# A change to a kernel

A Trainium2 kernel in raw Bass. Each change is traced through the code before it is run; then its result is given, and at the end why.

## The inputs

From the reference program:

~~~python
kernel_name = 'mk_adaln_d1_jaxref_r8_52db2d'
~~~

The reference program's inputs, by name, type and shape:

~~~text
L0_attn_x: float32 [8, 1024, 128]
L0_attn_Wq: float32 [128, 128]
L0_attn_Wk: float32 [128, 128]
L0_attn_Wv: float32 [128, 128]
L0_attn_Wbeta: float32 [128, 16]
L0_attn_b_beta: float32 [16]
L0_attn_Wo: float32 [128, 128]
L0_attn_b_o: float32 [128]
L0_attn_ln_g: float32 [128]
L0_attn_ln_b: float32 [128]
L0_ffn_ln_gamma: float32 [128]
L0_ffn_ln_beta: float32 [128]
L0_ffn_gate_w: float32 [8, 128]
L0_ffn_w1: float32 [8, 256, 128]
L0_ffn_w2: float32 [8, 128, 256]
L0_c: float32 [8, 128]
L0_wmod: float32 [128, 768]
~~~

## The kernel

This version passes the check below. Parts that the changes do not touch are left out, as marked.

~~~python
from contextlib import ExitStack
import concourse.bass as bass
from concourse import mybir
F32 = mybir.dt.float32
F32R = mybir.dt.float32r
U32 = mybir.dt.uint32
ALU = mybir.AluOpType
ACT = mybir.ActivationFunctionType
AX_X = mybir.AxisListType.X
P = 128
TILES = 4
TOK = TILES * P
EPS = 1e-5
GATE_FLOOR = 0.25
EXP_SQUARINGS = 2
SPLIT = (0, 1, 3, 4)
class Group:
    def __init__(self, b, k):
        self.b, self.k = b, k
    def __add__(self, n):
        return Group(self.b, self.k + n)
    def __sub__(self, n):
        return Group(self.b, self.k - n)
    @property
    def slot(self):
        return self.k % 2
    @property
    def number(self):
        return 2 * self.b + self.k
    @property
    def batch(self):
        return self.b + self.k // 2
def exists(group):
    return not isinstance(group.b, int) or group.number >= 0
def nth(group, per, n):
    return (2 * per) * group.b + (per * group.k + n)
def turn(group, by=16):
    return by * group.b + by * (group.k // 2 + 1)
def adaln_moe_kernel(nc, x, cT, wmod, wq, wk, wv, wbeta, b_beta, wo, vectors, gateT,
                     w1T, w2T, out):
    GROUPS = x.shape[0]
    BATCHES = cT.shape[1]
    HEADS = wbeta.shape[1]
    D = P // HEADS
    E = gateT.shape[1]
    assert GROUPS == 2 * BATCHES and E == 8
    with ExitStack() as ctx:
        def sb(name, shape, dt=F32):
            return ctx.enter_context(nc.sbuf_tensor(name, shape, dt))
        def psum(name, shape):
            return ctx.enter_context(nc.psum_tensor(name, shape, F32))
        def sem(name):
            return ctx.enter_context(nc.semaphore(name))
        up_ps = psum("up_ps", [P, 3, TOK])
        down_ps = psum("down_ps", [P, 2, TOK])
        ps0 = psum("ps0", [P, TOK])
        ps1 = psum("ps1", [P, TOK])
        ps2 = psum("ps2", [P, TOK])
        W2_SPLIT = max(SPLIT) + 1
        ident = sb("ident", [P, P])
        minus_half = sb("minus_half", [P, TILES])
# ... lines 62 to 73 left out
        Q, K, V, BETA, OUT = range(5)
# ... lines 75 to 95 left out
        row_cols = sb("row_cols", [P, BATCHES, 4])
        scale_h = sb("scale_h", [P, BATCHES])
        rows = sb("rows", [P, BATCHES, 4, P])
        SCALE_A, SHIFT_A, SCALE_B, SHIFT_B = range(4)
# ... lines 100 to 105 left out
        ln1_nmr = sb("ln1_nmr", [P, TILES])
        n1_tm = sb("n1_tm", [P, TOK])
        h_cm = sb("h_cm", [P, TOK])
        h_hi = sb("h_hi", [P, TOK], F32R)
        h_lo = sb("h_lo", [P, TOK], F32R)
        beta_tanh = sb("beta_tanh", [P, TOK])
        beta_cm = sb("beta_cm", [P, TOK])
        vsum_cm = sb("vsum_cm", [P, TOK])
        kv_cm = sb("kv_cm", [P, TOK])
        state_cm = sb("state_cm", [P, 2, TOK])
        o_cm = sb("o_cm", [P, TOK])
        o_hi = sb("o_hi", [P, TOK], F32R)
        o_lo = sb("o_lo", [P, TOK], F32R)
        z_cm = sb("z_cm", [P, TOK])
        xb_tm = sb("xb_tm", [P, 2, TOK])
        lnz_bn = sb("lnz_bn", [P, TILES, 6])
        lnz_mv = sb("lnz_mv", [P, TILES, 2])
        lnz_ve = sb("lnz_ve", [P, TILES])
        lnz_r = sb("lnz_r", [P, TILES])
        lnz_neg = sb("lnz_neg", [P, TILES])
        lnz_nmr = sb("lnz_nmr", [P, TILES])
        nz_tm = sb("nz_tm", [P, TOK])
        nza_tm = sb("nza_tm", [P, TOK])
        x2_tm = sb("x2_tm", [P, 4 * TOK])
# ... lines 130 to 177 left out
        consts = sem("consts")
# ... lines 179 to 181 left out
        mods_ps_done = sem("mods_ps_done")
        mod_cols_done = sem("mod_cols_done")
        half_b_beta_done = sem("half_b_beta_done")
        attn_split = sem("attn_split")
# ... lines 186 to 202 left out
        n1_done = sem("n1_done")
        n1_turned = sem("n1_turned")
        h_done = sem("h_done")
        h_hi_done = sem("h_hi_done")
        h_lo_done = sem("h_lo_done")
        beta_ps_done = sem("beta_ps_done")
        v_ps_done = sem("v_ps_done")
        k_ps_done = sem("k_ps_done")
        q_ps_done = sem("q_ps_done")
        beta_tanh_done = sem("beta_tanh_done")
        vsum_done = sem("vsum_done")
        beta_done = sem("beta_done")
        kv_done = sem("kv_done")
        scan_done = sem("scan_done")
        o_done = sem("o_done")
# ... lines 218 to 221 left out
        xb_done = sem("xb_done")
        z_turned = sem("z_turned")
        lnz_bn_done = sem("lnz_bn_done")
        lnz_mv_done = sem("lnz_mv_done")
        lnz_ve_done = sem("lnz_ve_done")
        lnz_r_done = sem("lnz_r_done")
        lnz_neg_done = sem("lnz_neg_done")
        lnz_nmr_done = sem("lnz_nmr_done")
        nz_done = sem("nz_done")
        nza_done = sem("nza_done")
        x2_done = sem("x2_done")
# ... lines 233 to 277 left out
        gated_turned = sem("gated_turned")
        out_done = sem("out_done")
        block = ctx.enter_context(nc.Block())
        def run(engine, slot):
            def step(experts, late, early):
                for s in range(E):
                    slot(s, experts, late, early)
            step(None, None, Group(0, 0))
            step(None, Group(0, 0), Group(0, 1))
            for k in range(2):
                step(Group(0, k), Group(0, k + 1), Group(0, k + 2))
            with engine.Fori(1, BATCHES - 2) as b:
                for k in range(2):
                    step(Group(b, k), Group(b, k + 1), Group(b, k + 2))
            for k in range(2):
                step(Group(BATCHES - 2, k), Group(BATCHES - 2, k + 1), Group(BATCHES - 2, k + 2))
            last = BATCHES - 1
            step(Group(last, 0), Group(last, 1), None)
            step(Group(last, 1), None, None)
        def tile(t):
            return slice(t * P, (t + 1) * P)
        def tiles_of(rows):
            return lambda t: rows[:, tile(t)]
        CHUNKS = 2 * E
        UP_BANK = [0, 1, 2] * 5 + [1]
        def chunk_before(c):
            for back in range(1, CHUNKS):
                if UP_BANK[(c - back) % CHUNKS] == UP_BANK[c]:
                    return (c - back) % CHUNKS, int(c < back)
        split_before = [sum(e < n for e in SPLIT) for n in range(E + 1)]
        NS = len(SPLIT)
        def first_of_all(g):
            return isinstance(g.b, int) and g.number == 0
        def has_next(g):
            return not (isinstance(g.b, int) and g.number + 1 >= GROUPS)
        def row_of(which, g, tiles=None):
            batch = g.batch
            if tiles is None:
                start = batch * (4 * P) + which * P
                flat = rows[:].rearrange("p b w c -> p (b w c)")
                return flat[:, start:start + P] if isinstance(start, int) else flat[:, bass.ds(start, P)]
            at = slice(batch, batch + 1) if isinstance(batch, int) else bass.ds(batch, 1)
            return rows[:, at, which, :].broadcast_to([P, TILES, P])
        def batch_col(cols_of_batches, g):
            batch = g.batch
            return cols_of_batches[:, batch:batch + 1] if isinstance(batch, int) \
                else cols_of_batches[:, bass.ds(batch, 1)]
        def x2_of(g, first=0, width=TOK):
            start = (g.batch % 2) * (2 * TOK) + (g.slot * TOK + first)
            return x2_tm[:, start:start + width] if isinstance(start, int) else x2_tm[:, bass.ds(start, width)]
        def settle(engine):
            engine.nop(nofuse=True)
        def by_tile(rows):
            return rows.rearrange("p (t c) -> p t c", t=TILES)
        def row_bank(b):
            return down_ps[:, b % 2, :]
        def gb_of(g):
            return batch_col(gates[:, 1, :], g)
        @block.sync
        def _(sp):
            def load_x(g):
                if exists(g - 2):
                    sp.wait_ge(n1_done, nth(g - 2, 1, 1))
                    settle(sp)
                    sp.wait_ge(xb_done, nth(g - 2, 1, 1))
                settle(sp)
                sp.dma_start(x_tm[:, g.slot, :], x[g.number]).then_inc(x_loaded[g.slot], 16)
# ... lines 345 to 355 left out
            def slot(s, experts, late, early):
                if s == 1 and early and has_next(early) and not first_of_all(early):
                    load_x(early + 1)
                if s == 0 and experts:
                    sp.wait_ge(comb_em_done, nth(experts, 1, 1))
                    settle(sp)
                    if exists(experts - 1):
                        sp.wait_ge(comb_spread, nth(experts - 1, E, E))
                        settle(sp)
                    sp.dma_start(comb_row[0:1, :], comb_em[:]).then_inc(row_loaded, 16)
                if s == 7 and experts and exists(experts - 1):
                    store(experts - 1)
            def store(g):
                sp.wait_ge(out_done, nth(g, 1, 1))
                settle(sp)
                sp.dma_start(out[g.number], out_tm[:, g.slot, :]).then_inc(stored[g.slot], 16)
# ... lines 372 to 376 left out
        def _(pool):
# ... lines 378 to 387 left out
            def rstd(g, mv, mv_done, ve, ve_done, r, r_done, r_used):
                pool.wait_ge(mv_done, nth(g, 1, 1))
                settle(pool)
                nc.gpsimd.tensor_scalar(ve[:], mv[:, :, 1], 1.0, EPS, ALU.mult, ALU.add).then_inc(ve_done, 1)
                pool.wait_ge(ve_done, nth(g, 1, 1))
                if exists(g - 1):
                    pool.wait_ge(r_used, nth(g - 1, 1, 1))
                nc.gpsimd.tensor_tensor(r[:], ve[:], minus_half[:], ALU.pow).then_inc(r_done, 1)
            def shift(g, mv, neg, neg_done, r, r_done, nmr, nmr_done):
                nc.gpsimd.tensor_scalar(neg[:], mv[:, :, 0], -1.0, 0.0, ALU.mult, ALU.add).then_inc(neg_done, 1)
                pool.wait_ge(neg_done, nth(g, 1, 1))
                settle(pool)
                pool.wait_ge(r_done, nth(g, 1, 1))
                nc.gpsimd.tensor_tensor(nmr[:], neg[:], r[:], ALU.mult).then_inc(nmr_done, 1)
            def ln1_scales(g):
                rstd(g, ln1_mv, ln1_mv_done, ln1_ve, ln1_ve_done, ln1_r, ln1_r_done, n1_done)
                shift(g, ln1_mv, ln1_neg, ln1_neg_done, ln1_r, ln1_r_done, ln1_nmr, ln1_nmr_done)
            def spread(g, e):
                if e == 0:
                    pool.wait_ge(row_loaded, nth(g, 16, 16))
                if e >= 4:
                    pool.wait_ge(scaled_done, nth(g, E, e - 3))
                elif exists(g - 1):
                    pool.wait_ge(scaled_done, nth(g - 1, E, e + 5))
                settle(pool)
                nc.gpsimd.partition_broadcast(comb_cm[:, e % 4, :], comb_row[0:1, e * TOK:(e + 1) * TOK], P)\
                    .then_inc(comb_spread, 1)
            def add_expert(g, e):
                pool.wait_ge(scaled_done, nth(g, E, e + 1))
                if e >= 2:
                    pool.wait_ge(sum_done, nth(g, E - 1, e - 1))
                nc.gpsimd.tensor_tensor(sum_cm[:, g.slot, :], sum_cm[:, g.slot, :], scaled_cm[:, e % 2, :], ALU.add)\
                    .then_inc(sum_done, 1)
            def slot(s, experts, late, early):
                if experts and s == 0 and exists(experts - 1):
                    add_expert(experts - 1, E - 1)
                if late:
                    if s == 0:
                        rstd(late, lnz_mv, lnz_mv_done, lnz_ve, lnz_ve_done, lnz_r, lnz_r_done, nz_done)
                        shift(late, lnz_mv, lnz_neg, lnz_neg_done, lnz_r, lnz_r_done, lnz_nmr, lnz_nmr_done)
                    if s == 2:
                        rstd(late, ln2_mv, ln2_mv_done, ln2_ve, ln2_ve_done, ln2_r, ln2_r_done, n2_done)
                        shift(late, ln2_mv, ln2_neg, ln2_neg_done, ln2_r, ln2_r_done, ln2_nmr, ln2_nmr_done)
                if early and s == 1:
                    pool.wait_ge(h_hi_done, nth(early, 1, 1))
                    if exists(early - 1):
                        pool.wait_ge(q_ps_done, nth(early - 1, 1, 1))
                    nc.gpsimd.tensor_tensor(h_lo[:], h_cm[:], h_hi[:].bitcast(F32), ALU.subtract)\
                        .then_inc(h_lo_done, 1)
                if experts:
                    if s == 0:
                        spread(experts, 0)
                    elif s == 1:
                        spread(experts, 1)
                        spread(experts, 2)
                    elif s < 7:
                        spread(experts, s + 1)
                    if s >= 2:
                        add_expert(experts, s - 1)
                if late and s == 4:
                    rstd(late, ln3_mv, ln3_mv_done, ln3_ve, ln3_ve_done, ln3_r, ln3_r_done, logits_scaled)
                if early:
                    if s == (7 if first_of_all(early) else 5):
                        if first_of_all(early):
                            pool.wait_ge(rows_done, 1)
                        elif first_of_all(early - 2):
                            pool.wait_ge(rows_done, BATCHES)
                        if exists(early - 2):
                            pool.wait_ge(x2_done, nth(early - 2, 1, 1))
                        settle(pool)
                        nc.gpsimd.tensor_tensor(by_tile(xb_tm[:, early.slot, :]), by_tile(x_tm[:, early.slot, :]),
                                                row_of(SHIFT_A, early, TILES), ALU.add).then_inc(xb_done, 1)
                    if s == 5 and first_of_all(early):
                        pool.wait_ge(w2_hi_done, 1)
                        nc.gpsimd.tensor_tensor(w2_lo[:], w2[:, 0:W2_SPLIT], w2_hi[:].bitcast(F32), ALU.subtract)\
                            .then_inc(w2_split, 1)
                    if s == 6 and has_next(early):
                        ln1_scales(early + 1)
            ln1_scales(Group(0, 0))
            run(pool, slot)
            add_expert(Group(BATCHES - 1, 1), E - 1)
        @block.scalar
        def _(act):
            act.dma_start(cols[:, 1:6], vectors).then_inc(s_weights["cols"], 16)
            act.dma_start(cols[:, 0:1], b_beta.rearrange("(h o) -> h o", o=1).broadcast_to([HEADS, D]))\
                .then_inc(s_weights["cols"], 16)
            act.dma_start(gate[:], gateT).then_inc(s_weights["gate"], 16)
            act.wait_ge(consts, 5)
            nc.scalar.activation(table_warm[:], minus_half[:], ACT.Gelu)
            act.wait_ge(s_weights["c"], 16)
            nc.scalar.activation(c_tanh[:], c_sb[:], ACT.Tanh, scale=0.5).then_inc(silu_tanh_done, 1)
            def first_norm(g):
                act.wait_ge(ln1_nmr_done, nth(g, 1, 1))
                if exists(g - 1):
                    act.wait_ge(n1_turned, nth(g - 1, 1, 1))
                normalize(n1_tm, tiles_of(x_tm[:, g.slot, :]), ln1_r, ln1_nmr, n1_done)
            def normalize(dst, src, r, nmr, done):
                for t in range(TILES):
                    ins = nc.scalar.activation(dst[:, tile(t)], src(t), ACT.Identity, scale=r[:, t:t + 1],
                                               bias=nmr[:, t:t + 1])
                ins.then_inc(done, 1)
            def gelu(g, e):
                for f in range(2):
                    c = 2 * e + f
                    act.wait_ge(up_done, nth(g, CHUNKS, c + 1))
                    if f == 0:
                        if e >= 2:
                            act.wait_ge(down_done, nth(g, E, e - 1))
                        elif exists(g - 1):
                            act.wait_ge(down_done, nth(g - 1, E, e + 7))
                    if e in SPLIT:
                        nc.scalar.activation(gelu_hi[:, e % 2, f, :], up_ps[:, UP_BANK[c], :], ACT.Gelu)\
                            .then_inc(gelu_hi_done, 1)
                    nc.scalar.activation(gelu_cm[:, e % 2, f, :], up_ps[:, UP_BANK[c], :], ACT.Gelu)\
                        .then_inc(gelu_done, 1)
            def gate_sum(g):
                act.wait_ge(sum_done, nth(g, E - 1, E - 1))
                if exists(g - 1):
                    act.wait_ge(gated_turned, nth(g - 1, 1, 1))
                settle(act)
                nc.scalar.activation(gated_cm[:], sum_cm[:, g.slot, :], ACT.Copy, scale=gb_of(g))\
                    .then_inc(gated_done, 1)
            def copy_rows(b):
                act.wait_ge(rows_ps_done, b + 1)
                nc.scalar.activation(rows[:, b].rearrange("p w c -> p (w c)"), row_bank(b), ACT.Copy)\
                    .then_inc(rows_done, 1)
            def slot(s, experts, late, early):
                if late and first_of_all(late) and s < BATCHES - 1:
                    copy_rows(s + 1)
                if s == 7 and late:
                    act.wait_ge(root_done, nth(late, 1, 1))
                    for n in range(EXP_SQUARINGS):
                        if n:
                            act.wait_ge(squared, nth(late, EXP_SQUARINGS, n))
                        elif exists(late - 1):
                            act.wait_ge(exp_sum_done, nth(late - 1, 1, 1))
                        nc.scalar.activation(powers[:, n + 1], powers[:, n], ACT.Square).then_inc(squared, 1)
                if experts and s == 0:
                    act.wait_ge(comb_turned, nth(experts, 1, 1))
                    if exists(experts - 1):
                        act.wait_ge(row_loaded, nth(experts - 1, 16, 16))
                    nc.scalar.activation(comb_em[:], ps2[0:E * TILES, 0:P], ACT.Copy).then_inc(comb_em_done, 1)
                if experts and s < 7:
                    gelu(experts, s + 1)
                if s == 7 and late:
                    gelu(late, 0)
                if late and s == 1:
                    act.wait_ge(lnz_nmr_done, nth(late, 1, 1))
                    if exists(late - 1):
                        act.wait_ge(nza_done, nth(late - 1, 1, 1))
                    normalize(nz_tm, tiles_of(ps0), lnz_r, lnz_nmr, nz_done)
                if late and s == 3:
                    act.wait_ge(ln2_nmr_done, nth(late, 1, 1))
                    if exists(late - 1):
                        act.wait_ge(n2c_done, nth(late - 1, 1, 1))
                    settle(act)
                    normalize(n2_tm, lambda t: x2_of(late, t * P, P), ln2_r, ln2_nmr, n2_done)
                if early and s == 7 and has_next(early):
                    first_norm(early + 1)
                if s == 5 and experts and exists(experts - 1):
                    gate_sum(experts - 1)
                if early:
                    if s == 0:
                        act.wait_ge(n1_turned, nth(early, 1, 1))
                        if first_of_all(early):
                            act.wait_ge(mod_cols_done, 1)
                        if exists(early - 1):
                            act.wait_ge(z_done, nth(early - 1, 1, 1))
                        settle(act)
                        nc.scalar.activation(h_cm[:], ps1[:], ACT.Identity, scale=batch_col(scale_h[:], early),
                                             bias=batch_col(mods[:, 0, :], early)).then_inc(h_done, 1)
                        act.wait_ge(h_done, nth(early, 1, 1))
                        if exists(early - 1):
                            act.wait_ge(q_ps_done, nth(early - 1, 1, 1))
                        nc.scalar.activation(h_hi[:], h_cm[:], ACT.Copy).then_inc(h_hi_done, 1)
                        if first_of_all(early):
                            act.wait_ge(s_weights["w1"], 16)
                            nc.scalar.activation(w1_hi[:], w1[:], ACT.Copy).then_inc(w1_hi_done, 1)
                    if s == 2:
                        act.wait_ge(beta_ps_done, nth(early, 1, 1))
                        if first_of_all(early):
                            act.wait_ge(half_b_beta_done, 1)
                        if exists(early - 1):
                            act.wait_ge(beta_done, nth(early - 1, 1, 1))
                        nc.scalar.activation(beta_tanh[:], ps1[:], ACT.Tanh, scale=0.5, bias=half_b_beta[:])\
                            .then_inc(beta_tanh_done, 1)
                        act.wait_ge(beta_tanh_done, nth(early, 1, 1))
                        if exists(early - 1):
                            act.wait_ge(scan_done, nth(early - 1, 1, 1))
                        nc.scalar.activation(beta_cm[:], beta_tanh[:], ACT.Identity, scale=0.5, bias=half[:])\
                            .then_inc(beta_done, 1)
                        act.wait_ge(v_ps_done, nth(early, 1, 1))
                        if exists(early - 1):
                            act.wait_ge(kv_done, nth(early - 1, 1, 1))
                        nc.scalar.activation(vsum_cm[:], ps0[:], ACT.Copy).then_inc(vsum_done, 1)
                        if first_of_all(early):
                            act.wait_ge(s_weights["w2"], 16)
                            nc.scalar.activation(w2_hi[:], w2[:, 0:W2_SPLIT], ACT.Copy).then_inc(w2_hi_done, 1)
                    if s == 5:
                        act.wait_ge(o_done, nth(early, 1, 1))
                        if exists(early - 1):
                            act.wait_ge(out_ps_done, nth(early - 1, 1, 1))
                        nc.scalar.activation(o_hi[:], o_cm[:], ACT.Copy).then_inc(o_hi_done, 1)
                        if first_of_all(early):
                            copy_rows(0)
                if late:
                    if s == 4:
                        act.wait_ge(h2_turned, nth(late, 1, 1))
                        if exists(late - 2):
                            act.wait_ge(up_done, nth(late - 2, CHUNKS, CHUNKS))
                        nc.scalar.activation(h2_hi[:, late.slot, :], ps2[:], ACT.Copy).then_inc(h2_hi_done, 1)
                    if s == 6:
                        act.wait_ge(below_done, nth(late, 1, 1))
                        if exists(late - 1):
                            act.wait_ge(root_done, nth(late - 1, 1, 1))
                        nc.scalar.activation(exp_tanh[:], below[:], ACT.Tanh, scale=0.5 / 2 ** EXP_SQUARINGS)\
                            .then_inc(exp_tanh_done, 1)
            first_norm(Group(0, 0))
            run(act, slot)
            gate_sum(Group(BATCHES - 1, 1))
        @block.vector
        def _(dve):
            done = [0]
            def then(ins):
                done[0] += 1
                ins.then_inc(setup_step, 1)
                dve.wait_ge(setup_step, done[0])
            def first_stats(g):
                dve.wait_ge(x_loaded[g.slot], turn(g))
                stats(g, tiles_of(x_tm[:, g.slot, :]), ln1_bn, ln1_bn_done, ln1_mv, ln1_mv_done, ln1_nmr_done)
            def stats(g, src, bn, bn_done, mv, mv_done, mv_used):
                settle(dve)
                for t in range(TILES):
                    ins = nc.vector.bn_stats(bn[:, t, :], src(t))
                ins.then_inc(bn_done, 1)
                dve.wait_ge(bn_done, nth(g, 1, 1))
                if exists(g - 1):
                    dve.wait_ge(mv_used, nth(g - 1, 1, 1))
                settle(dve)
                for t in range(TILES):
                    ins = nc.vector.bn_aggr(mv[:, t, :], bn[:, t, :])
                ins.then_inc(mv_done, 1)
            first_stats(Group(0, 0))
            dve.wait_ge(silu_tanh_done, 1)
            then(nc.vector.tensor_scalar(c_sig[:], c_tanh[:], 0.5, 0.5, ALU.mult, ALU.add))
# ... lines 633 to 635 left out
            def by_head(row):
                return row.rearrange("p (h d) -> p h d", h=HEADS)
            def repeated(row):
                return row.rearrange("p (h o) -> p h o", o=1).broadcast_to([P, HEADS, D])
            dve.wait_ge(s_weights["wbeta"], 16)
            nc.vector.tensor_copy(by_head(attn_w[:, BETA, :]), repeated(wbeta_sb[:]))
            dve.wait_ge(s_weights["wv"], 16)
            nc.vector.tensor_reduce(head_sums[:, 0, :], by_head(wv_sb[:]), AX_X, ALU.add)
            dve.wait_ge(mods_ps_done, 1)
            nc.vector.tensor_copy(mods[:, 0, :], ps0[:, 0:BATCHES])
            nc.vector.tensor_scalar(scale_h[:], ps0[:, BATCHES:2 * BATCHES], 1.0, None, ALU.add)\
                .then_inc(mod_cols_done, 1)
            dve.wait_ge(s_weights["wq"], 16)
            then(nc.vector.tensor_reduce(head_sums[:, 1, :], by_head(wq_sb[:]), AX_X, ALU.add))
# ... lines 650 to 673 left out
            def scale_expert(g, e):
                dve.wait_ge(down_done, nth(g, E, e + 1))
                dve.wait_ge(comb_spread, nth(g, E, e + 1))
                if e == 0:
                    if exists(g - 2):
                        dve.wait_ge(gated_done, nth(g - 2, 1, 1))
                    dst = sum_cm[:, g.slot, :]
                else:
                    if e >= 3:
                        dve.wait_ge(sum_done, nth(g, E - 1, e - 2))
                    elif exists(g - 1):
                        dve.wait_ge(sum_done, nth(g - 1, E - 1, 6 if e == 2 else 7))
                    dst = scaled_cm[:, e % 2, :]
                nc.vector.tensor_tensor(dst, down_ps[:, e % 2, :], comb_cm[:, e % 4, :], ALU.mult)\
                    .then_inc(scaled_done, 1)
            def gelu_low(g, e):
                dve.wait_ge(gelu_done, nth(g, CHUNKS, 2 * e + 2))
                dve.wait_ge(gelu_hi_done, nth(g, 2 * NS, 2 * split_before[e] + 2))
                nc.vector.tensor_tensor(gelu_lo[:, e % 2], gelu_cm[:, e % 2], gelu_hi[:, e % 2].bitcast(F32),
                                        ALU.subtract).then_inc(gelu_lo_done, 1)
            def add_residual(g):
                dve.wait_ge(gated_turned, nth(g, 1, 1))
                if exists(g - 2):
                    dve.wait_ge(stored[g.slot], turn(g - 2))
                nc.vector.tensor_tensor(out_tm[:, g.slot, :], ps0[:], x2_of(g), ALU.add)\
                    .then_inc(out_done, 1)
            def early_work(s, early):
                if s == 4:
                    dve.wait_ge(k_ps_done, nth(early, 1, 1))
                    dve.wait_ge(vsum_done, nth(early, 1, 1))
                    nc.vector.tensor_tensor(kv_cm[:], ps1[:], vsum_cm[:], ALU.mult).then_inc(kv_done, 1)
                    dve.wait_ge(beta_done, nth(early, 1, 1))
                    dve.wait_ge(kv_done, nth(early, 1, 1))
                    if exists(early - 2):
                        dve.wait_ge(o_done, nth(early - 2, 1, 1))
                    start = 0.0 if early.slot == 0 else state_cm[:, 0, TOK - 1:TOK]
                    nc.vector.tensor_tensor_scan(state_cm[:, early.slot, :], beta_cm[:], kv_cm[:], start,
                                                 ALU.mult, ALU.add).then_inc(scan_done, 1)
                    dve.wait_ge(scan_done, nth(early, 1, 1))
                    dve.wait_ge(q_ps_done, nth(early, 1, 1))
                    if exists(early - 1):
                        dve.wait_ge(o_lo_done, nth(early - 1, 1, 1))
                    nc.vector.tensor_tensor(o_cm[:], ps0[:], state_cm[:, early.slot, :], ALU.mult)\
                        .then_inc(o_done, 1)
                if s == 5:
                    dve.wait_ge(o_hi_done, nth(early, 1, 1))
                    nc.vector.tensor_tensor(o_lo[:], o_cm[:], o_hi[:].bitcast(F32), ALU.subtract)\
                        .then_inc(o_lo_done, 1)
                if s == 2 and first_of_all(early):
                    dve.wait_ge(w1_hi_done, 1)
                    nc.vector.tensor_tensor(w1_lo[:], w1[:], w1_hi[:].bitcast(F32), ALU.subtract)\
                        .then_inc(w1_split, 1)
                if s == 7:
                    dve.wait_ge(out_ps_done, nth(early, 1, 1))
                    if exists(early - 1):
                        dve.wait_ge(z_turned, nth(early - 1, 1, 1))
                    nc.vector.scalar_tensor_tensor(out=z_cm[:], in0=ps1[:], scalar=cols[:, 1:2], in1=h_cm[:],
                                                   op0=ALU.add, op1=ALU.add).then_inc(z_done, 1)
                if s == 7 and first_of_all(early):
                    dve.wait_ge(gate_ps_done, 1)
                    then(nc.vector.tensor_tensor(gate_mid[:], gate_gamma[:], ps2[:, 0:E], ALU.subtract))
                    nc.vector.tensor_copy(gate_bias[:], ps2[:, E:2 * E])
                    then(nc.vector.tensor_copy(gate_split_w[:, 0, :], gate_mid[:]))
                    nc.vector.tensor_tensor(gate_split_w[:, 1, :], gate_mid[:], gate_split_w[:, 0, :].bitcast(F32),
                                            ALU.subtract).then_inc(gate_split, 1)
            def late_work(s, late):
                if s == 0:
                    dve.wait_ge(z_turned, nth(late, 1, 1))
                    stats(late, tiles_of(ps0), lnz_bn, lnz_bn_done, lnz_mv, lnz_mv_done, lnz_nmr_done)
                if s == 1:
                    dve.wait_ge(nz_done, nth(late, 1, 1))
                    if not exists(late - 1):
                        dve.wait_ge(rows_done, 1)
                    elif first_of_all(late - 1):
                        dve.wait_ge(rows_done, BATCHES)
                    nc.vector.tensor_tensor(by_tile(nza_tm[:]), by_tile(nz_tm[:]), row_of(SCALE_A, late, TILES),
                                            ALU.mult).then_inc(nza_done, 1)
                    dve.wait_ge(nza_done, nth(late, 1, 1))
                    dve.wait_ge(xb_done, nth(late, 1, 1))
                    nc.vector.tensor_tensor(x2_of(late), nza_tm[:], xb_tm[:, late.slot, :], ALU.add)\
                        .then_inc(x2_done, 1)
                if s == 2:
                    dve.wait_ge(x2_done, nth(late, 1, 1))
                    stats(late, lambda t: x2_of(late, t * P, P), ln2_bn, ln2_bn_done, ln2_mv, ln2_mv_done, ln2_nmr_done)
                if s == 3:
                    dve.wait_ge(n2_done, nth(late, 1, 1))
                    nc.vector.tensor_tensor(by_tile(n2c_tm[:]), by_tile(n2_tm[:]), row_of(SCALE_B, late, TILES),
                                            ALU.mult).then_inc(n2c_done, 1)
                    dve.wait_ge(n2c_done, nth(late, 1, 1))
                    if exists(late - 1):
                        dve.wait_ge(h2_turned, nth(late - 1, 1, 1))
                    nc.vector.tensor_tensor(by_tile(h2_tm[:]), by_tile(n2c_tm[:]), row_of(SHIFT_B, late, TILES),
                                            ALU.add).then_inc(h2_done, 1)
                    dve.wait_ge(h2_done, nth(late, 1, 1))
                    stats(late, tiles_of(h2_tm), ln3_bn, ln3_bn_done, ln3_mv, ln3_mv_done, ln3_ve_done)
                if s == 6:
                    dve.wait_ge(logits_ps_done, nth(late, 1, 1))
# ... lines 771 to 807 left out
                    nc.vector.scalar_tensor_tensor(out=powers[:, 0], in0=exp_tanh[:], scalar=1.0, in1=exp_rec[:],
                                                   op0=ALU.add, op1=ALU.mult).then_inc(root_done, 1)
                if s == 7:
                    dve.wait_ge(squared, nth(late, EXP_SQUARINGS, EXP_SQUARINGS))
                    dve.wait_ge(chosen_done, nth(late, 1, 1))
                    nc.vector.tensor_reduce(exp_sum[:], powers[:, EXP_SQUARINGS], AX_X, ALU.add)\
                        .then_inc(exp_sum_done, 1)
                    nc.vector.tensor_tensor(exp_chosen[:], powers[:, EXP_SQUARINGS], chosen[:], ALU.mult)\
                        .then_inc(exp_chosen_done, 1)
                    dve.wait_ge(exp_sum_done, nth(late, 1, 1))
                    nc.vector.reciprocal(exp_sum_rec[:], exp_sum[:]).then_inc(exp_sum_rec_done, 1)
                    dve.wait_ge(exp_sum_rec_done, nth(late, 1, 1))
                    dve.wait_ge(exp_chosen_done, nth(late, 1, 1))
                    if exists(late - 1):
                        dve.wait_ge(comb_turned, nth(late - 1, 1, 1))
                    nc.vector.tensor_tensor(comb_tm[:].rearrange("p e t -> p t e"), exp_chosen[:],
                                            exp_sum_rec[:].rearrange("p (t o) -> p t o", o=1)
                                            .broadcast_to([P, TILES, E]), ALU.mult).then_inc(comb_done, 1)
            def slot(s, experts, late, early):
                if s == (4 if late and first_of_all(late) else 5) and late:
                    dve.wait_ge(h2_hi_done, nth(late, 1, 1))
                    nc.vector.tensor_tensor(h2_lo[:, late.slot, :], ps2[:], h2_hi[:, late.slot, :].bitcast(F32),
                                            ALU.subtract).then_inc(h2_lo_done, 1)
                if experts:
                    if s:
                        scale_expert(experts, s - 1)
                    elif exists(experts - 1):
                        scale_expert(experts - 1, E - 1)
                if early and s == 6 and has_next(early) and not first_of_all(early - 1):
                    first_stats(early + 1)
                if late:
                    late_work(s, late)
                if s == 7 and experts and exists(experts - 1):
                    add_residual(experts - 1)
                if early and s == 6 and first_of_all(early - 1):
                    first_stats(early + 1)
                if early:
                    early_work(s, early)
                if experts and s < 7 and s + 1 in SPLIT:
                    gelu_low(experts, s + 1)
                if late and s == 7 and 0 in SPLIT:
                    gelu_low(late, 0)
            run(dve, slot)
            scale_expert(Group(BATCHES - 1, 1), E - 1)
            add_residual(Group(BATCHES - 1, 1))
        @block.tensor
        def _(pe):
            pe.wait_ge(s_weights["wmod"], 16)
            pe.wait_ge(silu_done, 1)
            for n in range(6):
                ins = nc.tensor.matmul((ps0 if n < 2 else ps2)[:, n * BATCHES:(n + 1) * BATCHES], wmod_sb[:, n * P:(n + 1) * P], silu_c[:],
                                       start=True, stop=True)
                if n in (1, 5):
                    ins.then_inc(mods_ps_done, 1)
            def product(dst, w_hi, w_lo, x_hi, x_lo):
                nc.tensor.matmul(dst, w_hi, x_hi, start=True, stop=False)
                nc.tensor.matmul(dst, w_lo, x_hi, start=False, stop=False)
                return nc.tensor.matmul(dst, w_hi, x_lo, start=False, stop=True)
            def turn_tiles(dst, src):
                for t in range(TILES):
                    ins = nc.tensor.transpose(dst[:, tile(t)], src[:, tile(t)], ident[:])
                return ins
            def project(dst, which, x_hi, x_lo):
                return product(dst, attn_hi[:, which, :], attn_lo[:, which, :], x_hi[:], x_lo[:])
            def up(g, e):
                if e == 0:
                    pe.wait_ge(h2_hi_done, nth(g, 1, 1))
                    pe.wait_ge(h2_lo_done, nth(g, 1, 1))
                for f in range(2):
                    c = 2 * e + f
                    before, back = chunk_before(c)
                    if exists(g - back):
                        pe.wait_ge(gelu_done, nth(g - back, CHUNKS, before + 1))
                    w = slice(c * P, (c + 1) * P)
                    product(up_ps[:, UP_BANK[c], :], w1_hi[:, w], w1_lo[:, w],
                            h2_hi[:, g.slot, :], h2_lo[:, g.slot, :]).then_inc(up_done, 1)
            def down(g, e):
# ... lines 885 to 888 left out
                dst = down_ps[:, e % 2, :]
                if e in SPLIT:
                    for f in range(2):
                        pe.wait_ge(gelu_hi_done, nth(g, 2 * NS, 2 * split_before[e] + f + 1))
# ... lines 893 to 903 left out
            def turn_gated(g):
                pe.wait_ge(gated_done, nth(g, 1, 1))
                turn_tiles(ps0, gated_cm).then_inc(gated_turned, 1)
            def make_rows(b):
                if b == 0:
                    pe.wait_ge(row_cols_done, 1)
                if b >= 2:
                    pe.wait_ge(rows_done, b - 1)
                for j in range(4):
                    ins = nc.tensor.matmul(row_bank(b)[:, j * P:(j + 1) * P],
                                           row_cols[:, b, j:j + 1].broadcast_to([P, P]), ident[:],
                                           start=True, stop=True)
                ins.then_inc(rows_ps_done, 1)
            def slot(s, experts, late, early):
                if late and first_of_all(late) and s < BATCHES - 1:
                    make_rows(s + 1)
                if experts and s < 7:
                    up(experts, s + 1)
                if s == 0 and experts:
                    pe.wait_ge(comb_done, nth(experts, 1, 1))
                    nc.tensor.transpose(ps2[0:E * TILES, 0:P], comb_tm[:].rearrange("p e t -> p (e t)"), ident[:])\
                        .then_inc(comb_turned, 1)
                if s == 6 and late:
                    if not exists(late - 1):
                        pe.wait_ge(gate_split, 1)
                    pe.wait_ge(h2_lo_done, nth(late, 1, 1))
                    for t in range(TILES):
                        both = ps2[:, 2 * t * E:2 * (t + 1) * E]
                        nc.tensor.matmul(both, h2_hi[:, late.slot, tile(t)],
                                         gate_split_w[:].rearrange("p w e -> p (w e)"), start=True, stop=False)
                        ins = nc.tensor.matmul(both[:, 0:E], h2_lo[:, late.slot, tile(t)], gate_split_w[:, 0, :],
                                               start=False, stop=True)
                    ins.then_inc(logits_ps_done, 1)
                if s == 7 and late:
                    if not exists(late - 1):
                        pe.wait_ge(w1_split, 1)
                    up(late, 0)
                if s == 0 and late:
                    pe.wait_ge(z_done, nth(late, 1, 1))
                    turn_tiles(ps0, z_cm).then_inc(z_turned, 1)
                if s == 0 and early:
                    pe.wait_ge(n1_done, nth(early, 1, 1))
                    if not exists(early - 1):
                        pe.wait_ge(consts, 5)
                    turn_tiles(ps1, n1_tm).then_inc(n1_turned, 1)
                if s == 6:
                    if experts and exists(experts - 1):
                        if early:
                            pe.wait_ge(o_done, nth(early, 1, 1))
                        turn_gated(experts - 1)
                    if early:
                        pe.wait_ge(o_hi_done, nth(early, 1, 1))
                        pe.wait_ge(o_lo_done, nth(early, 1, 1))
                        pe.wait_ge(kv_done, nth(early, 1, 1))
                        project(ps1[:], OUT, o_hi, o_lo).then_inc(out_ps_done, 1)
                if experts:
                    if s == 0 and not exists(experts - 1):
                        pe.wait_ge(w2_split, 1)
                        pe.wait_ge(rows_done, BATCHES)
                    down(experts, s)
                if s == 4 and late:
                    pe.wait_ge(h2_done, nth(late, 1, 1))
                    if exists(late - 1):
                        pe.wait_ge(comb_em_done, nth(late - 1, 1, 1))
                    else:
                        pe.wait_ge(gate_split, 1)
                    turn_tiles(ps2, h2_tm).then_inc(h2_turned, 1)
                if s == 2 and early:
                    if not exists(early - 1):
                        pe.wait_ge(attn_split, 1)
                    pe.wait_ge(h_hi_done, nth(early, 1, 1))
                    pe.wait_ge(h_lo_done, nth(early, 1, 1))
                    project(ps1[:], BETA, h_hi, h_lo).then_inc(beta_ps_done, 1)
                    if late:
                        pe.wait_ge(nz_done, nth(late, 1, 1))
                    project(ps0[:], V, h_hi, h_lo).then_inc(v_ps_done, 1)
                if s == 3 and early:
                    pe.wait_ge(beta_tanh_done, nth(early, 1, 1))
                    project(ps1[:], K, h_hi, h_lo).then_inc(k_ps_done, 1)
                    pe.wait_ge(vsum_done, nth(early, 1, 1))
                    project(ps0[:], Q, h_hi, h_lo).then_inc(q_ps_done, 1)
                    if first_of_all(early):
                        make_rows(0)
                        pe.wait_ge(gate_gamma_done, 1)
                        nc.tensor.matmul(ps2[:, 0:E], mean_w[:], gate_gamma[:], start=True, stop=True)
                        nc.tensor.matmul(ps2[:, E:2 * E], cols[:, 3:4].broadcast_to([P, P]), gate[:],
                                         start=True, stop=True).then_inc(gate_ps_done, 1)
            run(pe, slot)
            turn_gated(Group(BATCHES - 1, 1))
def kernel(**inputs):
    import numpy as np
    import concourse.bacc as bacc
    from concourse import mybir as mb
    from concourse.bass_utils import run_bass_kernel_spmd
    def a(name):
        return np.asarray(inputs["L0_" + name])
    x = a("attn_x")
    B, S, C = x.shape
    groups = B * S // TOK
    E, F, _ = a("ffn_w1").shape
    arrays = {
        "x": x.reshape(groups, TILES, P, C).transpose(0, 2, 1, 3).reshape(groups, P, TOK),
        "cT": a("c").T,
        "wmod": a("wmod"),
# ... lines 1008 to 1016 left out
    args = [nc.dram_tensor("in_" + n, v.shape, mb.dt.from_np(v.dtype), kind="ExternalInput").ap()
            for n, v in arrays.items()]
    out = nc.dram_tensor("out", (groups, P, TOK), mb.dt.float32, kind="ExternalOutput").ap()
# ... lines 1020 to 1024 left out
~~~

## The check

Each version is built for the chip and then run in the instruction-level simulator with its race detector on. The run must end, and the outputs must be finite and agree with the reference within bounds. A version can fail by a data race, a semaphore race, a deadlock, NaN or inf, wrong values, a read of memory that it has not written, or a refusal by the build. The simulator fills memory that was never written with NaN and refuses most reads of bytes that still belong to an earlier tile. The race detector takes semaphore waits and drains, with what follows from them, as order. Queue order serves between TensorE's matmuls and transposes, except in the row-tile case below; on another engine it does not order a compute instruction's write after an earlier compute instruction's read, whatever the distance. It also counts as data races, when nothing orders them, two engines on one PSUM bank and 32-partition quadrant, reads included; two matmuls from different row tiles of one tiling mode into one bank and quadrant; and two Pool instructions in which different Q7 cores both read or both write the same 16 partitions, the cores being counted from each operand's start partition. A wait on an engine's compute instruction covers its earlier compute instructions. Most reads of SBUF or PSUM bytes last written under another tensor's name are refused, padding included.

## Change 1, to the kernel above

~~~diff
--- before.py
+++ after.py
@@ -13,7 +13,7 @@
 EPS = 1e-5
 GATE_FLOOR = 0.25
 EXP_SQUARINGS = 2
-SPLIT = (0, 1, 3, 4)
+SPLIT = (0, 1, 4)
 class Group:
     def __init__(self, b, k):
         self.b, self.k = b, k
@@ -447,6 +447,8 @@
                 if late and s == 4:
                     rstd(late, ln3_mv, ln3_mv_done, ln3_ve, ln3_ve_done, ln3_r, ln3_r_done, logits_scaled)
                 if early:
+                    if s == 4 and has_next(early):
+                        ln1_scales(early + 1)
                     if s == (7 if first_of_all(early) else 5):
                         if first_of_all(early):
                             pool.wait_ge(rows_done, 1)
@@ -461,8 +463,6 @@
                         pool.wait_ge(w2_hi_done, 1)
                         nc.gpsimd.tensor_tensor(w2_lo[:], w2[:, 0:W2_SPLIT], w2_hi[:].bitcast(F32), ALU.subtract)\
                             .then_inc(w2_split, 1)
-                    if s == 6 and has_next(early):
-                        ln1_scales(early + 1)
             ln1_scales(Group(0, 0))
             run(pool, slot)
             add_expert(Group(BATCHES - 1, 1), E - 1)
@@ -535,14 +535,14 @@
                     act.wait_ge(lnz_nmr_done, nth(late, 1, 1))
                     if exists(late - 1):
                         act.wait_ge(nza_done, nth(late - 1, 1, 1))
-                    normalize(nz_tm, tiles_of(ps0), lnz_r, lnz_nmr, nz_done)
+                    normalize(nz_tm, tiles_of(ps1), lnz_r, lnz_nmr, nz_done)
                 if late and s == 3:
                     act.wait_ge(ln2_nmr_done, nth(late, 1, 1))
                     if exists(late - 1):
                         act.wait_ge(n2c_done, nth(late - 1, 1, 1))
                     settle(act)
                     normalize(n2_tm, lambda t: x2_of(late, t * P, P), ln2_r, ln2_nmr, n2_done)
-                if early and s == 7 and has_next(early):
+                if early and s == 6 and has_next(early):
                     first_norm(early + 1)
                 if s == 5 and experts and exists(experts - 1):
                     gate_sum(experts - 1)
@@ -554,7 +554,7 @@
                         if exists(early - 1):
                             act.wait_ge(z_done, nth(early - 1, 1, 1))
                         settle(act)
-                        nc.scalar.activation(h_cm[:], ps1[:], ACT.Identity, scale=batch_col(scale_h[:], early),
+                        nc.scalar.activation(h_cm[:], ps0[:], ACT.Identity, scale=batch_col(scale_h[:], early),
                                              bias=batch_col(mods[:, 0, :], early)).then_inc(h_done, 1)
                         act.wait_ge(h_done, nth(early, 1, 1))
                         if exists(early - 1):
@@ -564,6 +564,10 @@
                             act.wait_ge(s_weights["w1"], 16)
                             nc.scalar.activation(w1_hi[:], w1[:], ACT.Copy).then_inc(w1_hi_done, 1)
                     if s == 2:
+                        act.wait_ge(v_ps_done, nth(early, 1, 1))
+                        if exists(early - 1):
+                            act.wait_ge(kv_done, nth(early - 1, 1, 1))
+                        nc.scalar.activation(vsum_cm[:], ps0[:], ACT.Copy).then_inc(vsum_done, 1)
                         act.wait_ge(beta_ps_done, nth(early, 1, 1))
                         if first_of_all(early):
                             act.wait_ge(half_b_beta_done, 1)
@@ -576,10 +580,6 @@
                             act.wait_ge(scan_done, nth(early - 1, 1, 1))
                         nc.scalar.activation(beta_cm[:], beta_tanh[:], ACT.Identity, scale=0.5, bias=half[:])\
                             .then_inc(beta_done, 1)
-                        act.wait_ge(v_ps_done, nth(early, 1, 1))
-                        if exists(early - 1):
-                            act.wait_ge(kv_done, nth(early - 1, 1, 1))
-                        nc.scalar.activation(vsum_cm[:], ps0[:], ACT.Copy).then_inc(vsum_done, 1)
                         if first_of_all(early):
                             act.wait_ge(s_weights["w2"], 16)
                             nc.scalar.activation(w2_hi[:], w2[:, 0:W2_SPLIT], ACT.Copy).then_inc(w2_hi_done, 1)
@@ -739,7 +739,7 @@
             def late_work(s, late):
                 if s == 0:
                     dve.wait_ge(z_turned, nth(late, 1, 1))
-                    stats(late, tiles_of(ps0), lnz_bn, lnz_bn_done, lnz_mv, lnz_mv_done, lnz_nmr_done)
+                    stats(late, tiles_of(ps1), lnz_bn, lnz_bn_done, lnz_mv, lnz_mv_done, lnz_nmr_done)
                 if s == 1:
                     dve.wait_ge(nz_done, nth(late, 1, 1))
                     if not exists(late - 1):
@@ -833,16 +833,14 @@
                         scale_expert(experts, s - 1)
                     elif exists(experts - 1):
                         scale_expert(experts - 1, E - 1)
-                if early and s == 6 and has_next(early) and not first_of_all(early - 1):
+                if early and s == 3 and has_next(early):
                     first_stats(early + 1)
                 if late:
                     late_work(s, late)
+                if early:
+                    early_work(s, early)
                 if s == 7 and experts and exists(experts - 1):
                     add_residual(experts - 1)
-                if early and s == 6 and first_of_all(early - 1):
-                    first_stats(early + 1)
-                if early:
-                    early_work(s, early)
                 if experts and s < 7 and s + 1 in SPLIT:
                     gelu_low(experts, s + 1)
                 if late and s == 7 and 0 in SPLIT:
@@ -940,12 +938,15 @@
                     up(late, 0)
                 if s == 0 and late:
                     pe.wait_ge(z_done, nth(late, 1, 1))
-                    turn_tiles(ps0, z_cm).then_inc(z_turned, 1)
+                    turn_tiles(ps1, z_cm).then_inc(z_turned, 1)
                 if s == 0 and early:
                     pe.wait_ge(n1_done, nth(early, 1, 1))
                     if not exists(early - 1):
                         pe.wait_ge(consts, 5)
-                    turn_tiles(ps1, n1_tm).then_inc(n1_turned, 1)
+                        pe.wait_ge(mod_cols_done, 1)
+                    if experts and exists(experts - 2):
+                        pe.wait_ge(out_done, nth(experts - 2, 1, 1))
+                    turn_tiles(ps0, n1_tm).then_inc(n1_turned, 1)
                 if s == 6:
                     if experts and exists(experts - 1):
                         if early:
@@ -973,10 +974,10 @@
                         pe.wait_ge(attn_split, 1)
                     pe.wait_ge(h_hi_done, nth(early, 1, 1))
                     pe.wait_ge(h_lo_done, nth(early, 1, 1))
-                    project(ps1[:], BETA, h_hi, h_lo).then_inc(beta_ps_done, 1)
+                    project(ps0[:], V, h_hi, h_lo).then_inc(v_ps_done, 1)
                     if late:
                         pe.wait_ge(nz_done, nth(late, 1, 1))
-                    project(ps0[:], V, h_hi, h_lo).then_inc(v_ps_done, 1)
+                    project(ps1[:], BETA, h_hi, h_lo).then_inc(beta_ps_done, 1)
                 if s == 3 and early:
                     pe.wait_ge(beta_tanh_done, nth(early, 1, 1))
                     project(ps1[:], K, h_hi, h_lo).then_inc(k_ps_done, 1)
~~~

### Trace

1. Hunks in order.
- `SPLIT` loses expert 3, which touches `NS`, `split_before`, and the gelu_hi/gelu_lo counts.
- Pool: `ln1_scales(early + 1)` moves from s 6 to s 4.
- ACT: `normalize(nz_tm...)` reads ps1 instead of ps0.
- ACT: `first_norm(early + 1)` moves from s 7 to s 6.
- ACT: `h_cm` reads ps0 instead of ps1.
- ACT: the vsum copy goes ahead of the beta activations.
- DVE: lnz `stats` reads ps1.
- DVE: `first_stats(early + 1)` moves to s 3 for every step, and `early_work` goes ahead of `add_residual`.
- PE: z turns into ps1 and n1 into ps0, with new waits on `mod_cols_done` and `out_done`. V goes ahead of BETA.

2. SPLIT. `W2_SPLIT` = max + 1 = 5, as before. NS = 3 and split_before = 0,1,2,2,2,3,3,3,3. ACT raises gelu_hi_done for e = 0,1,4, six per group. `gelu_low` waits nth(g,6,2), nth(g,6,4), nth(g,6,6), which agree. DVE issues 0 (late, s 7), 1 (s 0), 4 (s 3), in order. Can a gelu_hi slot be overwritten early? For e = 4, ACT waits down_done of expert 2, past expert 0. For the next group's e = 1 it waits nth(g-1,8,8). Part of `down` is left out. Expert 3 leaves the split branch as expert 2 already does, and gelu_cm[1] is rewritten for e = 5 only after down_done of expert 3. This closes on printed lines.

3. ps0 life in one step: n1 turn (s 0), ACT h_cm, V (s 2), ACT vsum, Q (s 3), DVE o_cm (s 4), gated turn (s 6), DVE residual (s 7).
- V waits `h_hi_done`, which ACT raises after waiting `h_done`.
- Q waits `vsum_done`.
- The gated turn waits `o_done` when early exists.
Each is closed by its own wait.

4. Is the n1 turn ordered after the residual read of ps0? `z_done` used to cover `out_done`, since the residual came first on DVE. Now z comes first, so it does not. The new line is `pe.wait_ge(out_done, nth(experts - 2, 1, 1))`. A step with experts g reads the residual of g-1, so the next step, experts g+1, needs (g+1)-2 = g-1. The index agrees.
- Step 0: ps0 was read by the mods copies, and `mod_cols_done` comes on the last of them.
- Steps 1 to 3 (experts None, G0, G1): no gated turn came before. The last reader is o_cm of the previous early, ahead of that group's z on DVE. PE has waited `z_done(late)` just above.
- Step 4 (experts G2, b = 1 in the loop): waits out_done 1, for G0, turned in step 3.
Closed for every step that has an early.

5. The tail has no n1 turn. Can the gated turn at s 6 overrun the previous residual? In step(last,0), PE at s 4 waits `h2_done(late)`. That comes from DVE's s 3 of this step, after the previous step's residual at s 7. In step(last,1) late is None, so the chain must be another. `gated_done((last,0))` follows sum_done 7. Pool raised that after scaled_done 8, from `scale_expert(experts - 1, E - 1)` at DVE's s 0, later on that queue than the residual of (last-1,1). A wait on an engine's compute instruction covers its earlier compute instructions, so DVE, Pool, ACT, PE is a complete chain. After `run`, the last `turn_gated` has the same chain through `scale_expert(last,1)`, which follows add_residual of (last,0).

6. ps1 life: z turn, DVE stats, ACT normalize, BETA, ACT tanh, K, DVE kv, OUT, DVE z.
- The z turn waits `z_done(late)`, the last reader of ps1 in the step before.
- ACT waits `lnz_nmr_done`, from Pool after `lnz_mv_done`, hence after DVE's bn_stats. Two engines therefore do not read the bank at once, which the Trainium skill counts as a collision even for reads.
- BETA waits `nz_done`, which carries both readers.
- K waits `beta_tanh_done`; OUT waits `kv_done`.
In step 0 late is None and no printed earlier use of ps1 exists. No gap.

7. vsum first on ACT. PE issues V, then waits nz_done (ACT s 1), then BETA. ACT at s 2 takes v_ps_done, then beta_ps_done, the same order, so there is no cycle. vsum_cm is rewritten after `kv_done(early-1)`. The scan waits `beta_done` and `kv_done` by name, so it never relied on vsum_done coming after beta. No wait was lost.

8. first_stats at s 3: does x arrive without a cycle? Step 0 needs G1, whose load is in the left-out prologue; the passing s 6 call needed it too, and SP's slot skips it. Step 1 needs G2: SP at s 1 waits n1_done(G0) and xb_done(G0). Pool gives the latter at s 7 of step 0 after rows_done 1, from ACT's `copy_rows(0)` at s 5 of step 0. PE's make_rows(0) at s 3 of step 0 precedes it. None depends on DVE in step 1. A middle step waits xb_done(early-1), from the previous step's Pool s 5, and SP's s 0 waits on `comb_em_done` and past spreads. SP's preceding store needs the previous step's residual, which lies before DVE's s 3. No cycle.

9. ln1 buffers. bn_stats rewrites ln1_bn, which bn_aggr read a step earlier; DVE queue order would not serve. Between them DVE waits on its own `kv_done` and `scan_done` at s 4, which cover it. From setup to step 0, the `then` waits do. ln1_mv waits `ln1_nmr_done(g-1)`.

10. Pool at s 4: ln1_mv_done(early+1) comes from DVE s 3, and n1_done(early) from ACT's previous s 6 or the first_norm before `run`. Ahead of it, add_expert(3) needs scale_expert(3) at DVE s 4, fed by PE s 3 and spread 3 at Pool s 2. rstd ln3 needs DVE s 3 and past logits. Rewriting ve follows the previous wait on r_done; rewriting neg follows this group's ve_done wait, which covers the earlier nmr read. ln1_r waits n1_done. All have partners.

11. ACT first_norm at s 6 waits ln1_nmr_done(early+1) (Pool s 4), and n1_tm is reused after n1_turned(early), at s 0. x_tm is reloaded only after n1_done and xb_done. Nothing at Pool s 4 waits for ACT s 6 of the same step, so this ends without a cycle.

12. The DVE swap at s 7: z waits out_ps_done, and PE's gated turn precedes OUT. The residual waits gated_turned and `stored` of g-2, a store SP issued a step earlier. PE's new out_done wait at s 0 needs only those, with no dependence on PE's own s 0. x2_tm has four slots: late L overwrites L-4, whose residual was read on DVE steps earlier, with DVE self-waits such as `nza_done` between. h_cm is rewritten after `z_done`, and z's read of it is covered.

13. Weighing: no fault was found in orders, counts or operands. The riskiest new access is the n1 turn into ps0 after z_done ceased to cover the residual. It is closed by the new `out_done` wait, and in the tail by h2_done and the scaled, sum, gated chain. What remains is the left-out part of `down`, whose counts may depend on SPLIT. The forecast is a pass.

Verdict before the run: it passes the check (chance of passing: 88 in 100).

### Result

The version passed the check.

## Why change 1 passed

A near version failed with a data race:

~~~text
PsumBankConflict: PSUM bank conflict (core 0): PE WRITE(ps0) and the earlier DVE READ(ps0) both use PSUM bank 5, partitions 0-31, and nothing orders them: the earlier instruction is DVE instruction #15 and engine PE is only synchronized with DVE instructions through #10.
Prior Instruction I-2081 : DVE TensorScalarPtr out=[dt.float32@scale_h_set:[[8, 128], [1, 8]]] in=[dt.float32@ps0_set+8:[[512, 128], [1, 8]], 1] op0=AluOpType.add reverse0=False op1=AluOpType.bypass reverse1=False apply_transpose=False is_tensor_scalar_addr=False is_scalar_tensor_tensor=False is_tensor_tensor_scan=False negate_second_output=False  update:S[mod_cols_done]++1
[cut]
~~~

From that version to this one:

~~~diff
--- before.py
+++ after.py
@@ -944,4 +944,5 @@
                     if not exists(early - 1):
                         pe.wait_ge(consts, 5)
+                        pe.wait_ge(mod_cols_done, 1)
                     if experts and exists(experts - 2):
                         pe.wait_ge(out_done, nth(experts - 2, 1, 1))
~~~

The change exchanges the roles of two PSUM tensors: the n1 transpose now writes `ps0`, and the z transpose writes `ps1`. The easiest break is the first `turn_tiles(ps0, n1_tm)`. `ps0` is also where the setup matmuls put the first two of the six modulation products, and DVE reads them there: `nc.vector.tensor_copy(mods[:, 0, :], ps0[:, 0:BATCHES])` and the `scale_h` tensor_scalar, which carries `.then_inc(mod_cols_done, 1)`. The added `pe.wait_ge(mod_cols_done, 1)` stands before the transpose and, being on the later of the two reads, covers both.

The near version lacks only that line. Its message names the pair's read: the TensorScalarPtr with output `scale_h_set`, input `ps0_set+8`, updating `mod_cols_done`, DVE instruction #15, while PE is synchronized with DVE only through #10. The PE write is on `ps0`; it is the first n1 transpose, PE's first write to `ps0` after the setup matmuls, and the one-line difference guards exactly that.

ACT's own `act.wait_ge(mod_cols_done, 1)` comes after `n1_turned`, so it cannot hold PE back. The rule comes from the message and the PSUM skill page: two engines on one bank and quadrant must be ordered. Before the change that transpose wrote `ps1`, so no such wait was needed.

For later steps, `pe.wait_ge(out_done, nth(experts - 2, 1, 1))` holds the transpose behind the residual read of `ps0`.

On a chip. No chip run of this version is shown, and a pass in the simulator leaves that open.

The trace in hindsight. The forecast was right. Step 4 decided it: it names the mods copies as earlier readers of ps0 and closes them with `mod_cols_done`, and it checks the `out_done` index for later steps.

Step 12 is false in "a store SP issued a step earlier": the residual of g stands in the step with experts g+1, and SP's `store(experts - 1)` issues the store of g-2 in the step with experts g-1, which is two steps earlier. Its conclusion does not suffer, since the store still comes before the wait.

Step 13 ranks the residual order as riskiest, while the near run shows the setup read. Steps 2 and 8 rest partly on left-out lines (`down`, the prologue load); the pass settles both for the simulator.

To carry over. When a change moves a first PSUM write to another tensor, check the setup code's readers of that tensor as well as the loop's, and find the wait on the writing engine that covers the last of them.
